# A change to a kernel

A Trainium2 kernel in Tile for eight cores. Each change is traced through the code before it is run; then its result is given, and at the end why.

## The inputs

From the reference program:

~~~python
kernel_name = 'mk_recurrent_d1_jaxref_r2_9564ea'
_drawn_inputs = setup_float32
def setup_float32(seed: int=0):
    np.random.seed(seed)
    _w = jnp.asarray
    def _L0_attn_setup():
        import jax, jax.numpy as jnp
        import numpy as np
        D_MODEL = 1024
        N_HEADS = 16
        HEAD_DIM = D_MODEL // N_HEADS
        SCALE = HEAD_DIM ** (-0.5)
        key = jax.random.key(0)
        ks = jax.random.split(key, 9)
        B, L, D = (4, 2048, D_MODEL)
        s = 1.0 / np.sqrt(D)
        inp = {'x': jax.random.normal(ks[0], (B, L, D), dtype=jnp.float32)}
        inp['Wq'] = jax.random.normal(ks[1], (D, D), dtype=jnp.float32) * s
        inp['bq'] = jnp.zeros((D,), dtype=jnp.float32)
        inp['Wk'] = jax.random.normal(ks[2], (D, D), dtype=jnp.float32) * s
        inp['bk'] = jnp.zeros((D,), dtype=jnp.float32)
        inp['Wv'] = jax.random.normal(ks[3], (D, D), dtype=jnp.float32) * s
        inp['bv'] = jnp.zeros((D,), dtype=jnp.float32)
        inp['Wo'] = jax.random.normal(ks[4], (D, D), dtype=jnp.float32) * s
        inp['bo'] = jnp.zeros((D,), dtype=jnp.float32)
        return inp
    _L0_attn_in = _L0_attn_setup()
    def _L0_ffn_setup():
        import jax, jax.numpy as jnp
        import numpy as np
        E = 8
        K = 2
        CAP = 256
        H = 1024
        F = 4096
        key = jax.random.key(0)
        ks = jax.random.split(key, 6)
        inp = {'hidden_states': jax.random.normal(ks[0], (2, 512, H), jnp.float32), 'router_w': jax.random.normal(ks[1], (E, H), jnp.float32) * (0.01 / np.sqrt(H)), 'w1': jax.random.normal(ks[2], (F, H), jnp.float32) * (1.0 / np.sqrt(H)), 'b1': jax.random.normal(ks[3], (F,), jnp.float32) * 0.01, 'w2': jax.random.normal(ks[4], (H, F), jnp.float32) * (1.0 / np.sqrt(F)), 'b2': jax.random.normal(ks[5], (H,), jnp.float32) * 0.01}
        return inp
    _L0_ffn_in = _L0_ffn_setup()
    _d = {'L0_attn_x': _L0_attn_in['x'], 'L0_attn_Wq': _L0_attn_in['Wq'], 'L0_attn_bq': _L0_attn_in['bq'], 'L0_attn_Wk': _L0_attn_in['Wk'], 'L0_attn_bk': _L0_attn_in['bk'], 'L0_attn_Wv': _L0_attn_in['Wv'], 'L0_attn_bv': _L0_attn_in['bv'], 'L0_attn_Wo': _L0_attn_in['Wo'], 'L0_attn_bo': _L0_attn_in['bo'], 'L0_ffn_router_w': _L0_ffn_in['router_w'], 'L0_ffn_w1': _L0_ffn_in['w1'], 'L0_ffn_b1': _L0_ffn_in['b1'], 'L0_ffn_w2': _L0_ffn_in['w2'], 'L0_ffn_b2': _L0_ffn_in['b2']}
    _x0 = _d['L0_attn_x']
    _d['L0_attn_x'] = jax.random.normal(jax.random.fold_in(jax.random.key(0), 1), (4, 1024, 1024), dtype=_x0.dtype)
    del _x0
    return _d
def setup_float32(seed=0):
    import zlib
    import numpy as np
    out = dict(_drawn_inputs(seed))
    spreads = {'L0_attn_bq': (0.0, 0.432),
     'L0_attn_bk': (0.0, 0.333),
     'L0_attn_bv': (0.0, 0.1),
     'L0_attn_bo': (0.0, 2.0)}
    factors = {'L0_ffn_b1': 8.0, 'L0_ffn_b2': 8.0}
    for name, (base, spread) in spreads.items():
        noise = np.random.default_rng([zlib.crc32(name.encode()), seed]).standard_normal(out[name].shape)
        drawn = base * np.exp(spread * noise) if base else spread * noise
        out[name] = jnp.asarray(drawn.astype(out[name].dtype))
    for name, factor in factors.items():
        out[name] = (out[name] * factor).astype(out[name].dtype)
    return out
def setup_inputs():
    return {k: jnp.asarray(v).astype(jnp.bfloat16) for k, v in setup_float32(0).items()}
~~~

## The kernel

This version passes the check below.

~~~python
import contextlib
import concourse.bass as bass
from concourse import mybir
from concourse.masks import make_identity, make_upper_triangular
ACT = mybir.ActivationFunctionType
ALU = mybir.AluOpType
AX = mybir.AxisListType
BF = mybir.dt.bfloat16
F32 = mybir.dt.float32
U32 = mybir.dt.uint32
I32 = mybir.dt.int32
ALL8 = ("core_a", "core_b", "hbm")
GROUPS = [list(range(8))]
NB = 4
D = 1024
CAP = 256.0
NT = 32
NQ = 4
NG = 2
H = 512
def input_shard_spec():
    return {
        "L0_attn_Wq": (ALL8, None),
        "L0_attn_Wk": (ALL8, None),
        "L0_attn_Wv": (ALL8, None),
        "L0_attn_Wo": ("hbm", None),
        "L0_attn_bq": (ALL8,),
        "L0_attn_bk": (ALL8,),
        "L0_attn_bv": (ALL8,),
        "L0_attn_bo": ("hbm",),
        "L0_ffn_w1": (ALL8, None),
        "L0_ffn_b1": (ALL8,),
        "L0_ffn_w2": (None, ALL8),
        "L0_ffn_b2": ("hbm",),
    }
def kernel(tc, ins, outs):
    nc = tc.nc
    out = outs[0]
    x = ins["L0_attn_x"]
    xrows = x[:, :, :].rearrange("b l d -> (b l) d")
    xhalf = x[:, :, :].rearrange("b l (h d) -> (b l h) d", h=2)
    orows = out[:, :, :].rearrange("b l d -> (b l) d")
    pid_s = nc.sync.partition_id()
    pid_v = nc.vector.partition_id()
    kvd = nc.dram_tensor("kvd", [NB * D, 128], BF)
    TT = nc.vector.tensor_tensor
    TS = nc.vector.tensor_scalar
    STT = nc.vector.scalar_tensor_tensor
    COPY = nc.vector.tensor_copy
    MM = nc.tensor.matmul
    def after(inst, dep):
        tc.add_manual_dep(inst.ins, dep.ins.name, mybir.DependencyInfo(
            mybir.DependencyClass.Sync, mybir.DependencyReason.DATA), reason="pace")
        return inst
    with (
        tc.sbuf_pool(name="const", bufs=1) as cp,
        tc.sbuf_pool(name="big", bufs=1) as bp,
        tc.sbuf_pool(name="work", bufs=2) as wp,
        tc.psum_pool(name="ps", bufs=2) as pp,
        contextlib.ExitStack() as early,
        contextlib.ExitStack() as late,
        tc.manual_schedule(engines={mybir.EngineType.PE, mybir.EngineType.DVE,
                                    mybir.EngineType.Activation, mybir.EngineType.Pool}),
    ):
        ep = early.enter_context(tc.sbuf_pool(name="early", bufs=1))
        rwn = ep.tile([8, D], BF, name="rwn")
        nc.scalar.dma_start(out=rwn[:], in_=ins["L0_ffn_router_w"][:, :])
        wnat = {n: ep.tile([128, D], BF, name="n_" + n) for n in ("Wk", "Wv", "Wq")}
        nc.scalar.dma_start(out=wnat["Wk"][:], in_=ins["L0_attn_Wk"][:, :])
        xs = ep.tile([128, NB, D], BF, name="xs")
        for b in range(NB):
            nc.sync.dma_start(out=xs[:, b, :], in_=x[b, bass.ds(pid_s * 128, 128), :])
        nc.sync.dma_start(out=wnat["Wv"][:], in_=ins["L0_attn_Wv"][:, :])
        bias_b = cp.tile([128, 7], BF, name="bias_b")
        for i, n in enumerate(("bq", "bk", "bv")):
            nc.sync.dma_start(out=bias_b[:, i:i + 1], in_=ins["L0_attn_" + n][:].rearrange("(p o) -> p o", o=1))
        nc.sync.dma_start(
            out=bias_b[:, 3:7], in_=ins["L0_ffn_b1"][:].rearrange("(t p) -> p t", p=128),
            allow_slow_non_contiguous=True)
        w1n = ep.tile([128, 4, D], BF, name="w1n")
        w2n = ep.tile([128, 8, 512], BF, name="w2n")
        won = ep.tile([128, 4, D], BF, name="won")
        bob = cp.tile([128, H], BF, name="bob")
        b2b = cp.tile([128, H], BF, name="b2b")
        ident = cp.tile([128, 128], BF, name="ident")
        make_identity(nc, ident[:])
        ones = cp.tile([128, 128], BF, name="ones")
        nc.vector.memset(ones[:], 1.0)
        triu = cp.tile([128, 128], BF, name="triu")
        make_upper_triangular(nc, triu[:])
        trim = cp.tile([128, 128], BF, name="trim")
        nc.gpsimd.tensor_tensor(out=trim[:], in0=triu[:], in1=ones[:], op=ALU.subtract)
        iota = cp.tile([128, 128], BF, name="iota")
        nc.gpsimd.iota(iota[:], [[1, 128]], base=0, channel_multiplier=0, allow_small_or_imprecise_dtypes=True)
        iota8 = cp.tile([128, 8], F32, name="iota8")
        nc.gpsimd.iota(iota8[:], [[1, 8]], base=0, channel_multiplier=0, allow_small_or_imprecise_dtypes=True)
        iotp = cp.tile([128, 1], F32, name="iotp")
        nc.gpsimd.iota(iotp[:], [[0, 1]], base=0, channel_multiplier=1, allow_small_or_imprecise_dtypes=True)
        iott = cp.tile([128, NT], F32, name="iott")
        nc.gpsimd.iota(iott[:], [[1, NT]], base=0, channel_multiplier=0, allow_small_or_imprecise_dtypes=True)
        iotL = cp.tile([128, 4, 16], BF, name="iotL")
        nc.gpsimd.iota(iotL[:], [[0, 4], [1, 16]], base=1, channel_multiplier=0, allow_small_or_imprecise_dtypes=True)
        iotc = cp.tile([128, 4, 2], F32, name="iotc")
        nc.gpsimd.iota(iotc[:], [[0, 4], [1, 2]], base=0, channel_multiplier=0, allow_small_or_imprecise_dtypes=True)
        mhalf = cp.tile([128, 1], F32, name="mhalf")
        nc.vector.memset(mhalf[:], -0.5)
        onesf = cp.tile([128, H], BF, name="onesf")
        nc.vector.memset(onesf[:], 1.0)
        segm = ep.tile([128, 16, NT], BF, name="segm")
        nc.gpsimd.memset(segm[:], 1.0)
        nc.gpsimd.memset(segm[:, :, 0:1], 0.0)
        def blocks(ap, n=8):
            return [ap[:, k * 128:(k + 1) * 128] for k in range(n)]
        def transpose8(dst, srcs, eng):
            ps = pp.tile([128, 8, 128], BF, name="tps", bufs=2)
            for j, s in enumerate(srcs):
                nc.tensor.transpose(ps[:, j, :], s, ident[:])
            if eng == "A":
                return nc.scalar.copy(dst, ps[:, 0:len(srcs), :])
            return COPY(out=dst, in_=ps[:, 0:len(srcs), :])
        def ln_part(xt, h, st6=None):
            if st6 is None:
                st6 = wp.tile([128, 2, 6], F32, name="st6")
            nc.vector.bn_stats(out=st6[:, h, :], in_=xt[:, h * 512:(h + 1) * 512])
            return st6
        def ln_stats(xt, stat, rstd, st6=None):
            if st6 is None:
                st6 = ln_part(xt, 0)
            ln_part(xt, 1, st6)
            nc.vector.bn_aggr(out=stat, in_=st6[:])
            TS(out=rstd, in0=stat[:, 1:2], scalar1=1e-5, scalar2=None, op0=ALU.add)
            nc.gpsimd.tensor_tensor(out=rstd, in0=rstd, in1=mhalf[:], op=ALU.pow)
        def ln_apply(xt, stat, rstd):
            xn = wp.tile([128, D], BF, name="xn")
            TS(out=xn[:], in0=xt, scalar1=stat[:, 0:1], scalar2=rstd, op0=ALU.subtract, op1=ALU.mult)
            return xn
        def exchange(dst, src, stream, **kw):
            with tc.collective(replica_groups=GROUPS, shared_outs=[dst], shared_ins=[],
                               sems=1, stream=stream) as cc:
                (recv,) = cc.sems
                inc = cc.remote_dma_broadcast_einops(dst, src, remote_sem=recv, **kw)
                return cc.wait_inc(recv, inc, acquire=[dst], acquire_for_writing=[])
        stat = ep.tile([128, NB, 2], F32, name="stat")
        rstd = ep.tile([128, NB], F32, name="rstd")
        lps = pp.tile([128, NB + 1, 8], F32, name="sm", bufs=1)
        rT = {}
        xnb = {}
        xT = {}
        def raw_T(b, eng):
            rT[b] = ep.tile([128, 8, 128], BF, name="rT", bufs=2)
            transpose8(rT[b][:], blocks(xs[:, b, :]), eng)
        def logits(b):
            for k in range(8):
                MM(lps[:, b, :], lhsT=rT[b][:, k, :], rhs=rwT[:, k, :], start=(k == 0), stop=(k == 7))
        def normalize(b):
            xnb[b] = ln_apply(xs[:, b, :], stat[:, b, :], rstd[:, b:b + 1])
        def send_x(b, eng):
            xo = wp.tile([128, 8, 128], BF, name="xo", bufs=2)
            ev = transpose8(xo[:], blocks(xnb[b]), eng)
            xT[b] = bp.tile([128, 8, 8, 128], BF, name=f"xT{b}", tag="xT", bufs=4)
            exchange(xT[b][:], xo[:], "x", repeat="R p k t -> S p R k t")
            return ev
        ln_stats(xs[:, 0, :], stat[:, 0, :], rstd[:, 0:1])
        part = ln_part(xs[:, 1, :], 0)
        normalize(0)
        ln_stats(xs[:, 1, :], stat[:, 1, :], rstd[:, 1:2], part)
        rwT = ep.tile([128, 8, 8], BF, name="rwT")
        rps = pp.tile([128, 8, 8], BF, name="tps", bufs=2)
        for k in range(8):
            nc.tensor.transpose(rps[:, k, :], rwn[:, k * 128:(k + 1) * 128], ident[:8, :8])
        nc.scalar.copy(rwT[:], rps[:])
        raw_T(0, "A")
        for k in range(8):
            MM(lps[:, NB, :], lhsT=ones[:], rhs=rwT[:, k, :], start=(k == 0), stop=(k == 7))
        send_x(0, "V")
        raw_T(1, "A")
        logits(0)
        ln_stats(xs[:, 2, :], stat[:, 2, :], rstd[:, 2:3])
        raw_T(2, "A")
        logits(1)
        ln_stats(xs[:, 3, :], stat[:, 3, :], rstd[:, 3:4])
        raw_T(3, "A")
        logits(2)
        logits(3)
        lraw = ep.tile([128, NB + 1, 8], F32, name="lraw")
        COPY(out=lraw[:], in_=lps[:])
        lg = ep.tile([128, NB, 8], F32, name="lg")
        top = ep.tile([128, NB, 8], F32, name="top")
        idx = ep.tile([128, NB, 8], U32, name="idx")
        pay = ep.tile([128, NB, 4], F32, name="pay")
        ex4 = ep.tile([128, NB, 8], F32, name="ex4")
        se = ep.tile([128, NB], F32, name="se")
        TT(out=lg[:], in0=lraw[:, NB:NB + 1, :].to_broadcast([128, NB, 8]),
           in1=stat[:, :, 0:1].to_broadcast([128, NB, 8]), op=ALU.mult)
        TT(out=lg[:], in0=lraw[:, 0:NB, :], in1=lg[:], op=ALU.subtract)
        TT(out=lg[:], in0=lg[:], in1=rstd[:].unsqueeze(2).to_broadcast([128, NB, 8]), op=ALU.mult)
        for b in range(NB):
            nc.vector.max(out=top[:, b, :], in_=lg[:, b, :])
        TT(out=ex4[:], in0=top[:], in1=top[:, :, 0:1].to_broadcast([128, NB, 8]), op=ALU.subtract)
        nc.scalar.activation(ex4[:], ex4[:], ACT.Exp)
        for b in range(NB):
            nc.vector.max_index(out=idx[:, b, :], in_max=top[:, b, :], in_values=lg[:, b, :])
        COPY(out=pay[:, :, 0:2], in_=idx[:, :, 0:2])
        nc.vector.tensor_reduce(out=se[:], in_=ex4[:], axis=AX.X, op=ALU.add)
        nc.vector.reciprocal(out=se[:], in_=se[:])
        TT(out=pay[:, :, 2:4], in0=ex4[:, :, 0:2], in1=se[:].unsqueeze(2).to_broadcast([128, NB, 2]), op=ALU.mult)
        pall = ep.tile([128, 8, NB, 4], F32, name="pall")
        exchange(pall[:], pay[:], "r", repeat="R p b v -> S p R b v")
        wT = {}
        def make_wT(n, eng):
            wT[n] = cp.tile([128, 8, 128], BF, name="T_" + n)
            return transpose8(wT[n][:], blocks(wnat[n]), eng)
        make_wT("Wk", "A")
        make_wT("Wv", "A")
        bias = cp.tile([128, 7], F32, name="bias")
        COPY(out=bias[:], in_=bias_b[:])
        normalize(1)
        send_x(1, "V")
        carry = cp.tile([128, NB], F32, name="carry")
        phk = {}
        kvs = {}
        def proj(w, xt, half):
            ps = pp.tile([128, 512], F32, name="mm", bufs=3)
            for k in range(8):
                MM(ps[:], lhsT=wT[w][:, k, :], rhs=xt[:, half * 4:half * 4 + 4, k, :],
                   start=(k == 0), stop=(k == 7))
            return ps
        def phi(ps, col):
            ex = wp.tile([128, 512], BF, name="phe")
            nc.scalar.activation(ex[:], ps[:], ACT.Exp, bias=bias[:, col:col + 1])
            re = wp.tile([128, 512], BF, name="phr")
            act = nc.scalar.activation(re[:], ps[:], ACT.Relu, bias=bias[:, col:col + 1])
            ph = wp.tile([128, 512], BF, name="ph")
            STT(out=ph[:], in0=ex[:], scalar=1.0, in1=re[:], op0=ALU.min, op1=ALU.add)
            return ph, act
        def k_half(b, half):
            phk[b, half], act = phi(proj("Wk", xT[b], half), 1)
            return act
        def v_half(b, half):
            psv = proj("Wv", xT[b], half)
            kv = wp.tile([128, H], F32, name="kv")
            STT(out=kv[:], in0=psv[:], scalar=bias[:, 2:3], in1=phk[b, half][:], op0=ALU.add, op1=ALU.mult,
                accum_out=carry[:, b:b + 1] if half == 0 else None)
            kvs[b, half] = wp.tile([128, H], BF, name="kvs")
            return nc.vector.tensor_tensor_scan(
                out=kvs[b, half][:], data0=onesf[:], data1=kv[:],
                initial=(0.0 if half == 0 else carry[:, b:b + 1]), op0=ALU.mult, op1=ALU.add)
        def kv_store(b, half):
            ps = pp.tile([128, 4, 128], BF, name="kps", bufs=1)
            for j in range(4):
                nc.tensor.transpose(ps[:, j, :], kvs[b, half][:, j * 128:(j + 1) * 128], ident[:])
            kvt = wp.tile([128, 4, 128], BF, name="kvt")
            nc.scalar.copy(kvt[:], ps[:])
            r0 = b * D + half * H
            nc.sync.dma_start(out=kvd[r0:r0 + H, :].rearrange("(j p) c -> p j c", p=128), in_=kvt[:])
        a00 = k_half(0, 0)
        for ft in range(4):
            after(nc.sync.dma_start(out=w1n[:, ft, :], in_=ins["L0_ffn_w1"][ft * 128:(ft + 1) * 128, :]), a00)
        after(nc.sync.dma_start(out=wnat["Wq"][:], in_=ins["L0_attn_Wq"][:, :]), a00)
        pe = ep.tile([128, 4, NT], F32, name="pe")
        COPY(out=pe[:].rearrange("p v (b r) -> p v b r", r=8), in_=pall[:].rearrange("p r b v -> p v b r"))
        oh = ep.tile([128, 16, NT], BF, name="oh")
        for j in range(2):
            TT(out=oh[:, j * 8:(j + 1) * 8, :], in0=iota8[:].unsqueeze(2).to_broadcast([128, 8, NT]),
               in1=pe[:, j, :].unsqueeze(1).to_broadcast([128, 8, NT]), op=ALU.is_equal)
        run = ep.tile([128, 16, NT], BF, name="run")
        nc.vector.tensor_tensor_scan(
            out=run[:].rearrange("p a t -> p (a t)"), data0=segm[:].rearrange("p a t -> p (a t)"),
            data1=oh[:].rearrange("p a t -> p (a t)"), initial=0.0, op0=ALU.mult, op1=ALU.add)
        v_half(0, 0)
        pos = pp.tile([128, 16, NT], F32, name="sm", bufs=1)
        MM(pos[:], lhsT=trim[:], rhs=oh[:], start=True, stop=False)
        MM(pos[:], lhsT=ones[:], rhs=run[:], start=False, stop=False)
        MM(pos[:, 8:16, :], lhsT=ones[:], rhs=run[:, 0:8, NT - 1:NT].to_broadcast([128, 8, NT]),
           start=False, stop=True)
        kp = ep.tile([128, 16, NT], BF, name="kp")
        STT(out=kp[:], in0=pos[:], scalar=CAP, in1=oh[:], op0=ALU.is_le, op1=ALU.mult)
        kj = ep.tile([128, 2, NT], F32, name="kj")
        nc.vector.tensor_reduce(
            out=kj[:], in_=kp[:].rearrange("p (j e) t -> p j t e", j=2), axis=AX.X, op=ALU.add)
        kept = ep.tile([128, NT], BF, name="kept")
        TT(out=kept[:], in0=kj[:, 0, :], in1=kj[:, 1, :], op=ALU.max)
        krun = ep.tile([128, NT], BF, name="krun")
        nc.vector.tensor_tensor_scan(
            out=krun[:], data0=onesf[:, :NT], data1=kept[:], initial=0.0, op0=ALU.mult, op1=ALU.add)
        k_half(0, 1)
        kv_store(0, 0)
        pk = pp.tile([128, 2, NT], F32, name="sm", bufs=1)
        MM(pk[:, 0, :], lhsT=trim[:], rhs=kept[:], start=True, stop=False)
        MM(pk[:, 0, :], lhsT=ones[:], rhs=krun[:], start=False, stop=True)
        MM(pk[:, 1, :], lhsT=ones[:], rhs=kept[:], start=True, stop=True)
        si = ep.tile([128, 3, NT], I32, name="si")
        STT(out=si[:, 0, :], in0=pk[:, 0, :], scalar=127.0, in1=kept[:], op0=ALU.add, op1=ALU.mult)
        TS(out=si[:, 1, :], in0=si[:, 0, :], scalar1=127, scalar2=None, op0=ALU.bitwise_and)
        TS(out=si[:, 2, :], in0=si[:, 0, :], scalar1=7, scalar2=None, op0=ALU.arith_shift_right)
        def mine(ap):
            return ap.rearrange("p (b r) -> p b r", r=8)[:, :, bass.ds(pid_v, 1)]
        hif = ep.tile([128, NB, 1], F32, name="hif")
        COPY(out=hif[:], in_=mine(si[:, 1, :]))
        lof = ep.tile([128, NB, 1], F32, name="lof")
        COPY(out=lof[:], in_=mine(si[:, 2, :]))
        til = ep.tile([128, NB, 1], F32, name="til")
        TS(out=til[:], in0=mine(iott[:]), scalar1=1.0, scalar2=None, op0=ALU.add)
        pj = ep.tile([128, 2, NT], F32, name="pj")
        TT(out=pj[:], in0=kj[:], in1=pe[:, 2:4, :], op=ALU.mult)
        ptok = ep.tile([128, NB, 1], F32, name="ptok")
        TT(out=ptok[:], in0=mine(pj[:, 0, :]), in1=mine(pj[:, 1, :]), op=ALU.add)
        rhsB = ep.tile([128, NB, 3, 16], BF, name="rhsB")
        ohl = ep.tile([128, NB, 16], BF, name="ohl")
        TT(out=ohl[:], in0=iotL[:], in1=lof[:].to_broadcast([128, NB, 16]), op=ALU.is_equal)
        TS(out=rhsB[:, :, 0, :], in0=ohl[:], scalar1=iotp[:, 0:1], scalar2=None, op0=ALU.mult)
        TT(out=rhsB[:, :, 1, :], in0=ohl[:], in1=til[:].to_broadcast([128, NB, 16]), op=ALU.mult)
        TT(out=rhsB[:, :, 2, :], in0=ohl[:], in1=ptok[:].to_broadcast([128, NB, 16]), op=ALU.mult)
        ohh = ep.tile([128, NB, 128], BF, name="ohh")
        for b in range(NB):
            TS(out=ohh[:, b, :], in0=iota[:], scalar1=hif[:, b, 0:1], scalar2=None, op0=ALU.is_equal)
        fl = ep.tile([128, 2, NT], F32, name="fl")
        STT(out=fl[:, 0, :], in0=pk[:, 1, :], scalar=0.0, in1=iott[:], op0=ALU.is_gt, op1=ALU.mult)
        TS(out=fl[:, 1, :], in0=pk[:, 1, :], scalar1=128.0, scalar2=64.0, op0=ALU.is_ge, op1=ALU.mult)
        v_half(0, 1)
        pl = pp.tile([128, 48], F32, name="sm", bufs=1)
        for b in range(NB):
            MM(pl[:], lhsT=ohh[:, b, :], rhs=rhsB[:, b, :, :], start=(b == 0), stop=(b == NB - 1))
        slo = ep.tile([128, 48], BF, name="slo")
        COPY(out=slo[:], in_=pl[:])
        sla = ep.tile([128, 8, 48], BF, name="sla")
        exchange(sla[:], slo[:], "r", repeat="R p v -> S p R v")
        k_half(1, 0)
        kv_store(0, 1)
        sl = ep.tile([128, 3, 16], F32, name="sl")
        nc.vector.tensor_reduce(out=sl[:].rearrange("p v s -> p (v s)"),
                                in_=sla[:].rearrange("p r v -> p v r"), axis=AX.X, op=ALU.add)
        tokf = ep.tile([128, 16], F32, name="tokf")
        STT(out=tokf[:], in0=sl[:, 1, :], scalar=128.0, in1=sl[:, 0, :], op0=ALU.mult, op1=ALU.add)
        tokc = ep.tile([128, 16], F32, name="tokc")
        TS(out=tokc[:], in0=tokf[:], scalar1=-128.0, scalar2=0.0, op0=ALU.add, op1=ALU.max)
        own = ep.tile([128, NG, 1], U32, name="own")
        COPY(out=own[:], in_=tokc[:].rearrange("p (g r) -> p g r", g=NG)[:, :, bass.ds(pid_v, 1)])
        xg = [ep.tile([128, D], BF, name=f"xg{g}") for g in range(NG)]
        gat = []
        for g in range(NG):
            gat.append(nc.gpsimd.indirect_dma_start(
                out=xg[g][:], out_offset=None, in_=xrows,
                in_offset=bass.IndirectOffsetOnAxis(ap=own[:, g, :], axis=0)))
        ix2 = ep.tile([128, 16, 2], F32, name="ix2")
        STT(out=ix2[:], in0=tokc[:].unsqueeze(2).to_broadcast([128, 16, 2]), scalar=2.0,
            in1=iotc[:, 0:1, :].to_broadcast([128, 16, 2]), op0=ALU.mult, op1=ALU.add)
        own2 = cp.tile([128, NQ, 1], U32, name="own2")
        COPY(out=own2[:], in_=ix2[:].rearrange("p (q j) c -> p q (j c)", q=NQ)[:, :, bass.ds(pid_v, 1)])
        hp2 = ep.tile([128, 16, 2], F32, name="hp2")
        TS(out=hp2[:], in0=sl[:, 2, :].unsqueeze(2).to_broadcast([128, 16, 2]),
           scalar1=0.5, scalar2=None, op0=ALU.mult)
        hp = cp.tile([128, NQ, 1], F32, name="hp")
        COPY(out=hp[:], in_=hp2[:].rearrange("p (q j) c -> p q (j c)", q=NQ)[:, :, bass.ds(pid_v, 1)])
        tok = cp.tile([128, 16], U32, name="tok")
        COPY(out=tok[:], in_=tokc[:])
        toks = cp.tile([128, 16], U32, name="toks")
        tk2 = ep.tile([128, 16], F32, name="tk2")
        TS(out=tk2[:], in0=sl[:, 1, :], scalar1=0.5, scalar2=32768.0, op0=ALU.is_lt, op1=ALU.mult)
        STT(out=toks[:], in0=tokf[:], scalar=-128.0, in1=tk2[:], op0=ALU.add, op1=ALU.add)
        TT(out=fl[:, 1, :], in0=fl[:, 1, :], in1=iott[:], op=ALU.add)
        flm = ep.tile([128, 2], F32, name="flm")
        nc.vector.tensor_reduce(out=flm[:, 0:1], in_=fl[:, 0, :], axis=AX.X, op=ALU.max)
        nc.vector.tensor_reduce(out=flm[:, 1:2], in_=fl[:, 1, :], axis=AX.X, op=ALU.min)
        fli = cp.tile([128, 2], I32, name="fli")
        COPY(out=fli[:], in_=flm[:])
        normalize(2)
        send_x(2, "V")
        v_half(1, 0)
        k_half(1, 1)
        kv_store(1, 0)
        gstat = cp.tile([128, NG, 2], F32, name="gstat")
        grstd = cp.tile([128, NG], F32, name="grstd")
        gT = []
        def norm_g(g):
            ln_stats(xg[g][:], gstat[:, g, :], grstd[:, g:g + 1])
            return ln_apply(xg[g][:], gstat[:, g, :], grstd[:, g:g + 1])
        def send_g(g, xn):
            xo = wp.tile([128, 8, 128], BF, name="xo", bufs=2)
            ev = transpose8(xo[:], blocks(xn), "V")
            gT.append(bp.tile([128, 8, 8, 128], BF, name=f"gT{g}", tag="xT", bufs=4))
            exchange(gT[g][:], xo[:], "x", repeat="R p k t -> S p R k t")
            return ev
        xn = norm_g(0)
        v_half(1, 1)
        send_g(0, xn)
        kv_store(1, 1)
        make_wT("Wq", "A")
        k_half(2, 0)
        w1T = cp.tile([128, 4, 8, 128], BF, name="w1T")
        ev = send_g(1, norm_g(1))
        after(nc.sync.dma_start(out=w2n[:], in_=ins["L0_ffn_w2"][:, :].rearrange("(t p) f -> p t f", p=128)), ev)
        v_half(2, 0)
        for ft in range(4):
            ev = transpose8(w1T[:, ft, :, :], blocks(w1n[:, ft, :]), "AV"[ft % 2])
        after(nc.sync.dma_start(out=won[:], in_=ins["L0_attn_Wo"][:, :].rearrange("(t p) d -> p t d", p=128)), ev)
        after(nc.sync.dma_start(out=bob[:], in_=ins["L0_attn_bo"][:].partition_broadcast(128)), ev)
        after(nc.sync.dma_start(out=b2b[:], in_=ins["L0_ffn_b2"][:].partition_broadcast(128)), ev)
        normalize(3)
        send_x(3, "V")
        kv_store(2, 0)
        last = nc.values_load(fli[0:1, 0:1], min_val=0, max_val=NT - 1,
                              skip_runtime_bounds_check_because="a tile index from a max over 0..31")
        def kv_half(b, half):
            k_half(b, half)
            v_half(b, half)
            kv_store(b, half)
        with tc.If(last >= 20):
            kv_half(2, 1)
            with tc.If(last >= 24):
                kv_half(3, 0)
                with tc.If(last >= 28):
                    kv_half(3, 1)
        first = nc.sync.value_load(fli[0:1, 1:2], min_val=0, max_val=127)
        copies = iter(range(NT))
        def copy_tile(dep):
            t = next(copies, None)
            if t is not None:
                after(nc.sync.dma_start(
                    out=orows[t * 128:(t + 1) * 128, :], in_=xrows[t * 128:(t + 1) * 128, :], cond=(first <= t)), dep)
        w2T = cp.tile([128, 4, D], BF, name="w2T")
        for hh in range(4):
            ps = pp.tile([128, 4, 2, 128], BF, name="tps", bufs=2)
            for ft in range(4):
                for j in range(2):
                    nc.tensor.transpose(ps[:, ft, j, :], w2n[:, 2 * hh + j, ft * 128:(ft + 1) * 128], ident[:])
            o = w2T[:, :, hh * 256:(hh + 1) * 256]
            if hh % 2:
                COPY(out=o, in_=ps[:].rearrange("p f j h -> p f (j h)"))
            else:
                nc.scalar.copy(o, ps[:].rearrange("p f j h -> p f (j h)"))
        woT = cp.tile([128, 8, H], BF, name="woT")
        for et in range(4):
            transpose8(woT[:, :, et * 128:(et + 1) * 128], blocks(won[:, et, :]), "AV"[et % 2])
        early.close()
        lp = late.enter_context(tc.sbuf_pool(name="late", bufs=1, reuse_waits="tile"))
        xf = [lp.tile([128, H], BF, name=f"xf{q}") for q in range(NQ)]
        kvg, pq, ctr, hT, s2 = {}, {}, {}, {}, {}
        def gather_kv(g):
            kvg[g] = lp.tile([128, 8, 128], BF, name="kvg", bufs=2)
            for r in range(8):
                nc.gpsimd.indirect_dma_start(
                    out=kvg[g][:, r, :], out_offset=None, in_=kvd[:, :],
                    in_offset=bass.IndirectOffsetOnAxis(ap=tok[:, g * 8 + r:g * 8 + r + 1], axis=0))
        def gather_x(q):
            nc.gpsimd.indirect_dma_start(
                out=xf[q][:], out_offset=None, in_=xhalf,
                in_offset=bass.IndirectOffsetOnAxis(ap=own2[:, q, :], axis=0))
        def q_proj(g):
            pq[g] = [phi(proj("Wq", gT[g], half), 0)[0] for half in range(2)]
        def context(g):
            kps = pp.tile([128, 8, 128], BF, name="tps", bufs=2)
            for r in range(8):
                nc.tensor.transpose(kps[:, r, :], kvg[g][:, r, :], ident[:])
            ctx = lp.tile([128, 4, 2, 2, 128], BF, name="ctx")
            for half in range(2):
                STT(out=ctx[:, :, 0, half, :], in0=kps[:, half * 4:half * 4 + 4, :], scalar=0.125,
                    in1=pq[g][half][:].rearrange("p (r t) -> p r t", t=128), op0=ALU.mult, op1=ALU.mult)
            nc.gpsimd.tensor_copy(out=ctx[:, :, 1, :, :], in_=ctx[:, :, 0, :, :])
            ctr[g] = lp.tile([128, 8, 2, 128], BF, name="ctr", bufs=2)
            exchange(ctr[g][:], ctx[:].rearrange("p j c h t -> p (j c) h t"), "c",
                     rearrange="R p S h t -> S p R h t")
        def ffn1(q):
            hT[q] = lp.tile([128, 4, H], BF, name="hT", bufs=2)
            for ft in range(4):
                ps = pp.tile([128, 512], F32, name="mm", bufs=3)
                for k in range(8):
                    MM(ps[:], lhsT=w1T[:, ft, k, :], rhs=gT[q // 2][:, (q % 2) * 4:(q % 2) * 4 + 4, k, :],
                       start=(k == 0), stop=(k == 7))
                act = nc.scalar.activation(hT[q][:, ft, :], ps[:], ACT.Gelu, bias=bias[:, 3 + ft:4 + ft])
                copy_tile(act)
        def ffn2(q):
            yt = lp.tile([128, 4, 2, H], BF, name="yt", bufs=2)
            for j in range(4):
                for c in range(2):
                    ps = pp.tile([128, 512], F32, name="mm", bufs=3)
                    for ft in range(4):
                        MM(ps[:], lhsT=hT[q][:, ft, j * 128:(j + 1) * 128], rhs=w2T[:, ft, c * H:c * H + H],
                           start=(ft == 0), stop=(ft == 3))
                    if c:
                        ev = COPY(out=yt[:, j, c, :], in_=ps[:])
                    else:
                        ev = nc.scalar.copy(yt[:, j, c, :], ps[:])
                    copy_tile(ev)
            yr = lp.tile([128, 8, H], BF, name="yr", bufs=2)
            exchange(yr[:], yt[:].rearrange("p j c e -> p (j c) e"), "y", rearrange="R p S e -> S p R e")
            return yr
        def out_proj(q):
            sps = pp.tile([128, H], F32, name="sps", bufs=1)
            for r in range(8):
                MM(sps[:], lhsT=ctr[q // 2][:, r, q % 2, :], rhs=woT[:, r, :], start=(r == 0), stop=(r == 7))
            s2[q] = lp.tile([128, H], F32, name="s2", bufs=2)
            TT(out=s2[q][:], in0=sps[:], in1=bob[:], op=ALU.add)
        def finish(q, yr):
            TT(out=yr[:, 0:4, :], in0=yr[:, 0:4, :], in1=yr[:, 4:8, :], op=ALU.add)
            TT(out=yr[:, 0:2, :], in0=yr[:, 0:2, :], in1=yr[:, 2:4, :], op=ALU.add)
            f = lp.tile([128, H], F32, name="f")
            TT(out=f[:], in0=yr[:, 0, :], in1=yr[:, 1, :], op=ALU.add)
            TT(out=f[:], in0=f[:], in1=b2b[:], op=ALU.add)
            th = lp.tile([128, H], F32, name="th")
            nc.scalar.activation(th[:], f[:], ACT.Tanh, scale=hp[:, q, 0:1])
            STT(out=f[:], in0=th[:], scalar=1.0, in1=f[:], op0=ALU.add, op1=ALU.mult)
            STT(out=f[:], in0=f[:], scalar=hp[:, q, 0:1], in1=s2[q][:], op0=ALU.mult, op1=ALU.mult)
            res = lp.tile([128, H], BF, name="res", bufs=2)
            TT(out=res[:], in0=f[:], in1=xf[q][:], op=ALU.add)
            og = lp.tile([128, 8, H], BF, name="og", bufs=2)
            exchange(og[:], res[:], "o", repeat="R p e -> S p R e")
            return og
        def scatter(q, og):
            for j in range(4):
                sc = nc.gpsimd.indirect_dma_start(
                    out=orows, out_offset=bass.IndirectOffsetOnAxis(
                        ap=toks[:, q * 4 + j:q * 4 + j + 1], axis=0),
                    in_=og[:, 2 * j:2 * j + 2, :].rearrange("p c e -> p (c e)"), in_offset=None,
                    bounds_check=NB * D - 1, oob_is_err=False)
                tc.declare_no_dep(sc.ins, group="scatter", reason="distinct rows")
                tc.add_to_no_dep_group("scatter", sc.ins)
        q_proj(0)
        gather_kv(0)
        ffn1(0)
        context(0)
        gather_x(0)
        gather_x(1)
        y0 = ffn2(0)
        q_proj(1)
        gather_kv(1)
        ffn1(1)
        context(1)
        out_proj(0)
        gather_x(2)
        gather_x(3)
        o0 = finish(0, y0)
        y1 = ffn2(1)
        out_proj(1)
        ffn1(2)
        scatter(0, o0)
        o1 = finish(1, y1)
        out_proj(2)
        y2 = ffn2(2)
        scatter(1, o1)
        ffn1(3)
        out_proj(3)
        o2 = finish(2, y2)
        y3 = ffn2(3)
        scatter(2, o2)
        o3 = finish(3, y3)
        scatter(3, o3)
~~~

## The check

Each version is built for the chip and then run in the instruction-level simulator with its race detector on. The run must end, and the outputs must be finite and agree with the reference within bounds. A version can fail by a data race, a semaphore race, a deadlock, NaN or inf, wrong values, a read of memory that it has not written, or a refusal by the build. The simulator fills memory that was never written with NaN and refuses most reads of bytes that still belong to an earlier tile. Tile gives a tile its slot at its first write; tiles of one tag take their slots in the order in which the code first writes them, while other ready work may be reordered; a deadlock over slots is found when the kernel is built.

## Change 1, to the kernel above

~~~diff
--- before.py
+++ after.py
@@ -233,13 +233,24 @@
             ph = wp.tile([128, 512], BF, name="ph")
             STT(out=ph[:], in0=ex[:], scalar=1.0, in1=re[:], op0=ALU.min, op1=ALU.add)
             return ph, act
+        psk = {}
+        def k_proj(b, half):
+            psk[b, half] = proj("Wk", xT[b], half)
+        def k_phi(b, half):
+            phk[b, half], act = phi(psk[b, half], 1)
+            return act
         def k_half(b, half):
-            phk[b, half], act = phi(proj("Wk", xT[b], half), 1)
-            return act
+            k_proj(b, half)
+            return k_phi(b, half)
         def v_half(b, half):
-            psv = proj("Wv", xT[b], half)
+            v_proj(b, half)
+            v_sum(b, half)
+        psv = {}
+        def v_proj(b, half):
+            psv[b, half] = proj("Wv", xT[b], half)
+        def v_sum(b, half):
             kv = wp.tile([128, H], F32, name="kv")
-            STT(out=kv[:], in0=psv[:], scalar=bias[:, 2:3], in1=phk[b, half][:], op0=ALU.add, op1=ALU.mult,
+            STT(out=kv[:], in0=psv[b, half][:], scalar=bias[:, 2:3], in1=phk[b, half][:], op0=ALU.add, op1=ALU.mult,
                 accum_out=carry[:, b:b + 1] if half == 0 else None)
             kvs[b, half] = wp.tile([128, H], BF, name="kvs")
             return nc.vector.tensor_tensor_scan(
@@ -253,10 +264,6 @@
             nc.scalar.copy(kvt[:], ps[:])
             r0 = b * D + half * H
             nc.sync.dma_start(out=kvd[r0:r0 + H, :].rearrange("(j p) c -> p j c", p=128), in_=kvt[:])
-        a00 = k_half(0, 0)
-        for ft in range(4):
-            after(nc.sync.dma_start(out=w1n[:, ft, :], in_=ins["L0_ffn_w1"][ft * 128:(ft + 1) * 128, :]), a00)
-        after(nc.sync.dma_start(out=wnat["Wq"][:], in_=ins["L0_attn_Wq"][:, :]), a00)
         pe = ep.tile([128, 4, NT], F32, name="pe")
         COPY(out=pe[:].rearrange("p v (b r) -> p v b r", r=8), in_=pall[:].rearrange("p r b v -> p v b r"))
         oh = ep.tile([128, 16, NT], BF, name="oh")
@@ -267,7 +274,13 @@
         nc.vector.tensor_tensor_scan(
             out=run[:].rearrange("p a t -> p (a t)"), data0=segm[:].rearrange("p a t -> p (a t)"),
             data1=oh[:].rearrange("p a t -> p (a t)"), initial=0.0, op0=ALU.mult, op1=ALU.add)
-        v_half(0, 0)
+        ev1 = k_half(0, 0)
+        for ft in range(4):
+            after(nc.sync.dma_start(out=w1n[:, ft, :], in_=ins["L0_ffn_w1"][ft * 128:(ft + 1) * 128, :]), ev1)
+        after(nc.sync.dma_start(out=wnat["Wq"][:], in_=ins["L0_attn_Wq"][:, :]), ev1)
+        for i in range(4):
+            after(nc.sync.dma_start(out=w2n[:, 2 * i:2 * i + 2, :], in_=ins["L0_ffn_w2"][i * 256:(i + 1) * 256, :].rearrange(
+                "(t p) f -> p t f", p=128)), ev1)
         pos = pp.tile([128, 16, NT], F32, name="sm", bufs=1)
         MM(pos[:], lhsT=trim[:], rhs=oh[:], start=True, stop=False)
         MM(pos[:], lhsT=ones[:], rhs=run[:], start=False, stop=False)
@@ -283,8 +296,7 @@
         krun = ep.tile([128, NT], BF, name="krun")
         nc.vector.tensor_tensor_scan(
             out=krun[:], data0=onesf[:, :NT], data1=kept[:], initial=0.0, op0=ALU.mult, op1=ALU.add)
-        k_half(0, 1)
-        kv_store(0, 0)
+        v_proj(0, 0)
         pk = pp.tile([128, 2, NT], F32, name="sm", bufs=1)
         MM(pk[:, 0, :], lhsT=trim[:], rhs=kept[:], start=True, stop=False)
         MM(pk[:, 0, :], lhsT=ones[:], rhs=krun[:], start=False, stop=True)
@@ -317,7 +329,7 @@
         fl = ep.tile([128, 2, NT], F32, name="fl")
         STT(out=fl[:, 0, :], in0=pk[:, 1, :], scalar=0.0, in1=iott[:], op0=ALU.is_gt, op1=ALU.mult)
         TS(out=fl[:, 1, :], in0=pk[:, 1, :], scalar1=128.0, scalar2=64.0, op0=ALU.is_ge, op1=ALU.mult)
-        v_half(0, 1)
+        k_proj(0, 1)
         pl = pp.tile([128, 48], F32, name="sm", bufs=1)
         for b in range(NB):
             MM(pl[:], lhsT=ohh[:, b, :], rhs=rhsB[:, b, :, :], start=(b == 0), stop=(b == NB - 1))
@@ -325,8 +337,11 @@
         COPY(out=slo[:], in_=pl[:])
         sla = ep.tile([128, 8, 48], BF, name="sla")
         exchange(sla[:], slo[:], "r", repeat="R p v -> S p R v")
-        k_half(1, 0)
-        kv_store(0, 1)
+        v_sum(0, 0)
+        k_phi(0, 1)
+        v_proj(0, 1)
+        kv_store(0, 0)
+        k_proj(1, 0)
         sl = ep.tile([128, 3, 16], F32, name="sl")
         nc.vector.tensor_reduce(out=sl[:].rearrange("p v s -> p (v s)"),
                                 in_=sla[:].rearrange("p r v -> p v r"), axis=AX.X, op=ALU.add)
@@ -364,11 +379,12 @@
         nc.vector.tensor_reduce(out=flm[:, 1:2], in_=fl[:, 1, :], axis=AX.X, op=ALU.min)
         fli = cp.tile([128, 2], I32, name="fli")
         COPY(out=fli[:], in_=flm[:])
-        normalize(2)
-        send_x(2, "V")
-        v_half(1, 0)
+        v_sum(0, 1)
+        k_phi(1, 0)
+        v_proj(1, 0)
+        kv_store(0, 1)
         k_half(1, 1)
-        kv_store(1, 0)
+        v_sum(1, 0)
         gstat = cp.tile([128, NG, 2], F32, name="gstat")
         grstd = cp.tile([128, NG], F32, name="grstd")
         gT = []
@@ -382,42 +398,23 @@
             exchange(gT[g][:], xo[:], "x", repeat="R p k t -> S p R k t")
             return ev
         xn = norm_g(0)
-        v_half(1, 1)
+        v_proj(1, 1)
+        kv_store(1, 0)
         send_g(0, xn)
+        v_sum(1, 1)
+        make_wT("Wq", "A")
+        w1T = cp.tile([128, 4, 8, 128], BF, name="w1T")
+        for ft in range(4):
+            transpose8(w1T[:, ft, :, :], blocks(w1n[:, ft, :]), "AV"[ft % 2])
         kv_store(1, 1)
-        make_wT("Wq", "A")
-        k_half(2, 0)
-        w1T = cp.tile([128, 4, 8, 128], BF, name="w1T")
+        normalize(2)
+        send_x(2, "V")
         ev = send_g(1, norm_g(1))
-        after(nc.sync.dma_start(out=w2n[:], in_=ins["L0_ffn_w2"][:, :].rearrange("(t p) f -> p t f", p=128)), ev)
-        v_half(2, 0)
-        for ft in range(4):
-            ev = transpose8(w1T[:, ft, :, :], blocks(w1n[:, ft, :]), "AV"[ft % 2])
         after(nc.sync.dma_start(out=won[:], in_=ins["L0_attn_Wo"][:, :].rearrange("(t p) d -> p t d", p=128)), ev)
         after(nc.sync.dma_start(out=bob[:], in_=ins["L0_attn_bo"][:].partition_broadcast(128)), ev)
         after(nc.sync.dma_start(out=b2b[:], in_=ins["L0_ffn_b2"][:].partition_broadcast(128)), ev)
         normalize(3)
         send_x(3, "V")
-        kv_store(2, 0)
-        last = nc.values_load(fli[0:1, 0:1], min_val=0, max_val=NT - 1,
-                              skip_runtime_bounds_check_because="a tile index from a max over 0..31")
-        def kv_half(b, half):
-            k_half(b, half)
-            v_half(b, half)
-            kv_store(b, half)
-        with tc.If(last >= 20):
-            kv_half(2, 1)
-            with tc.If(last >= 24):
-                kv_half(3, 0)
-                with tc.If(last >= 28):
-                    kv_half(3, 1)
-        first = nc.sync.value_load(fli[0:1, 1:2], min_val=0, max_val=127)
-        copies = iter(range(NT))
-        def copy_tile(dep):
-            t = next(copies, None)
-            if t is not None:
-                after(nc.sync.dma_start(
-                    out=orows[t * 128:(t + 1) * 128, :], in_=xrows[t * 128:(t + 1) * 128, :], cond=(first <= t)), dep)
         w2T = cp.tile([128, 4, D], BF, name="w2T")
         for hh in range(4):
             ps = pp.tile([128, 4, 2, 128], BF, name="tps", bufs=2)
@@ -429,12 +426,13 @@
                 COPY(out=o, in_=ps[:].rearrange("p f j h -> p f (j h)"))
             else:
                 nc.scalar.copy(o, ps[:].rearrange("p f j h -> p f (j h)"))
-        woT = cp.tile([128, 8, H], BF, name="woT")
-        for et in range(4):
-            transpose8(woT[:, :, et * 128:(et + 1) * 128], blocks(won[:, et, :]), "AV"[et % 2])
-        early.close()
-        lp = late.enter_context(tc.sbuf_pool(name="late", bufs=1, reuse_waits="tile"))
-        xf = [lp.tile([128, H], BF, name=f"xf{q}") for q in range(NQ)]
+        first = nc.sync.value_load(fli[0:1, 1:2], min_val=0, max_val=127)
+        copies = iter(range(NT - 1, -1, -1))
+        def copy_tile(dep):
+            t = next(copies, None)
+            if t is not None:
+                after(nc.sync.dma_start(
+                    out=orows[t * 128:(t + 1) * 128, :], in_=xrows[t * 128:(t + 1) * 128, :], cond=(first <= t)), dep)
         kvg, pq, ctr, hT, s2 = {}, {}, {}, {}, {}
         def gather_kv(g):
             kvg[g] = lp.tile([128, 8, 128], BF, name="kvg", bufs=2)
@@ -456,12 +454,13 @@
             for half in range(2):
                 STT(out=ctx[:, :, 0, half, :], in0=kps[:, half * 4:half * 4 + 4, :], scalar=0.125,
                     in1=pq[g][half][:].rearrange("p (r t) -> p r t", t=128), op0=ALU.mult, op1=ALU.mult)
-            nc.gpsimd.tensor_copy(out=ctx[:, :, 1, :, :], in_=ctx[:, :, 0, :, :])
+            COPY(out=ctx[:, :, 1, :, :], in_=ctx[:, :, 0, :, :])
             ctr[g] = lp.tile([128, 8, 2, 128], BF, name="ctr", bufs=2)
             exchange(ctr[g][:], ctx[:].rearrange("p j c h t -> p (j c) h t"), "c",
                      rearrange="R p S h t -> S p R h t")
         def ffn1(q):
-            hT[q] = lp.tile([128, 4, H], BF, name="hT", bufs=2)
+            if q:
+                hT[q] = lp.tile([128, 4, H], BF, name="hT", bufs=1) if q % 2 else hT[0]
             for ft in range(4):
                 ps = pp.tile([128, 512], F32, name="mm", bufs=3)
                 for k in range(8):
@@ -515,13 +514,35 @@
                     bounds_check=NB * D - 1, oob_is_err=False)
                 tc.declare_no_dep(sc.ins, group="scatter", reason="distinct rows")
                 tc.add_to_no_dep_group("scatter", sc.ins)
+        hT[0] = cp.tile([128, 4, H], BF, name="hT0")
         q_proj(0)
+        ffn1(0)
+        k_half(2, 0)
+        v_half(2, 0)
+        woT = cp.tile([128, 8, H], BF, name="woT")
+        for et in range(4):
+            transpose8(woT[:, :, et * 128:(et + 1) * 128], blocks(won[:, et, :]), "AV"[et % 2])
+        kv_store(2, 0)
+        last = nc.values_load(fli[0:1, 0:1], min_val=0, max_val=NT - 1,
+                              skip_runtime_bounds_check_because="a tile index from a max over 0..31")
+        def kv_half(b, half):
+            k_half(b, half)
+            v_half(b, half)
+            kv_store(b, half)
+        with tc.If(last >= 20):
+            kv_half(2, 1)
+            with tc.If(last >= 24):
+                kv_half(3, 0)
+                with tc.If(last >= 28):
+                    kv_half(3, 1)
+        early.close()
+        lp = late.enter_context(tc.sbuf_pool(name="late", bufs=1, reuse_waits="tile"))
+        xf = [lp.tile([128, H], BF, name=f"xf{q}") for q in range(NQ)]
         gather_kv(0)
-        ffn1(0)
-        context(0)
+        y0 = ffn2(0)
         gather_x(0)
         gather_x(1)
-        y0 = ffn2(0)
+        context(0)
         q_proj(1)
         gather_kv(1)
         ffn1(1)
~~~

### Trace

1. The diff, hunk by hunk.
- Hunk 1: `k_half` is split into `k_proj` and `k_phi`, and `v_half` into `v_proj` and `v_sum`. Tags touched: PSUM `mm` (3 slots) and work tags `phe`, `phr`, `ph`, `kv`, `kvs` (2 slots each).
- Hunks 2 and 3: `k_half(0, 0)` moves after the `run` scan. The loads of `w1n` and `Wq` are now paced by `ev1`, and `w2n` is loaded in four pieces.
- Hunks 4 to 6: the `v_proj(0, 0)`, `k_proj(0, 1)`, `v_sum(0, 0)`, `k_phi(0, 1)`, `v_proj(0, 1)`, `kv_store(0, 0)`, `k_proj(1, 0)` order is new.
- Hunk 7: `normalize(2)`/`send_x(2)` leave this place; batch 0 half 1 and batch 1 work is staggered.
- Hunk 8: `w1T` is built earlier, x2 is sent between g0 and g1 (tag `xT`, 4 slots), and the batch 2 work, `last` and the `If` blocks are removed here.
- Hunk 9: `woT`, `early.close()`, `lp` and `xf` are removed here; `copies` runs from 31 down to 0.
- Hunk 10: the copy of ctx goes to the Vector engine; `hT[0]` becomes a const tile, and `hT` in `lp` has one slot.
- Hunk 11: `q_proj(0)`, `ffn1(0)`, then `k_half(2, 0)`, `v_half(2, 0)`, `woT`, `kv_store(2, 0)`, the `If` blocks, `early.close()`, `lp`, `gather_kv(0)`, `ffn2(0)`, `context(0)`.

2. Names. `v_half` calls `v_proj` and `v_sum`, defined just below it, and its first call is `v_half(2, 0)`, much later. `psk` and `psv` are filled by `k_proj`/`v_proj` before each reader. `v_half` now returns None, but no caller uses a return value. These close.

3. PSUM tag `mm`, 3 slots. k(0,0) takes 0, v(0,0) takes 1, k(0,1) takes 2. The next tile, v(0,1), needs slot 0, released by `k_phi(0, 0)` inside `k_half(0, 0)`. k(1,0) needs slot 1, released by `v_sum(0, 0)`, which precedes it. v(1,0) needs slot 2, released by `k_phi(0, 1)`. k(1,1) needs slot 0, released by `v_sum(0, 1)`. v(1,1) needs slot 1, released by `k_phi(1, 0)`. Every release precedes its taker in code order, so this closes.

4. Tag `xT`, 4 slots. The order is x0, x1, g0, x2, g1, x3. g1 takes x0's slot, last read by `v_proj(0, 1)`; x3 takes x1's slot, last read by `v_proj(1, 1)`. Both reads are earlier in the code. Closes.

5. Load of `w2n`. Piece i covers rows i*256 to i*256+255 as `(t p) f`, so t is 0..1 and goes to `w2n[:, 2i:2i+2, :]`. With i = 3 this is rows 768..1023 into blocks 6 and 7. All 1024 rows are covered before the `w2T` transposes. Closes.

6. Space. In the late phase `hT` shrinks from 8192 to 4096 bytes per partition and `hT0` adds 4096 in const, so the sum is unchanged. In the early phase only 4096 bytes are added: `early` is about 60 KB against about 84 KB for `late`, so that phase is far from the peak. Closes.

7. `hT`. `ffn1(0)` writes `hT[0]`, the const tile. At q = 1 and 3 the one-slot `lp` tile is used; at q = 2 the conditional gives `hT[0]` again. `ffn2(0)` reads it before `ffn1(2)` writes it, and `ffn2(1)` reads slot `hT` before `ffn1(3)`. Tile orders these accesses. Closes.

8. ctx copy on the Vector engine: bf16 SBUF to SBUF, same partitions, disjoint bytes. Legal.

9. Tag `ph` in the work pool. The line is `ph = wp.tile([128, 512], BF, name="ph")` in `wp`, declared with `bufs=2`. Users in first-write order: k(0,0), k(0,1), k(1,0), k(1,1), then `q_proj(0)` half 0 and half 1, then `k_half(2, 0)`.
- k(1,0) takes slot 0 after `v_sum(0, 0)`. k(1,1) takes slot 1 after `v_sum(0, 1)`. Both are earlier, so these close.
- `q_proj(0)` half 0 takes slot 0 after `v_sum(1, 0)`, and half 1 takes slot 1 after `v_sum(1, 1)`. These close too.

10. Question: when are the two `q_proj(0)` tiles freed? They are kept by `pq[g] = [phi(proj("Wq", gT[g], half), 0)[0] for half in range(2)]`, and their only reader is in `context(0)`: `in1=pq[g][half][:].rearrange("p (r t) -> p r t", t=128)`. In the old order no `phi` stood between `q_proj(0)` and `context(0)`; `ffn1(0)` uses Gelu and no `ph` tile. In the new order `k_half(2, 0)` stands between them and calls `phi` at once.

11. Follow the seventh `ph` tile. Both slots hold `pq[0][0]` and `pq[0][1]`. The write `STT(out=ph[:], in0=ex[:], scalar=1.0, in1=re[:], ...)` for k(2,0) needs slot 0, hence the end of the `pq[0][0]` read in `context(0)`. That read is a Vector instruction placed later. The Vector engine is listed in `tc.manual_schedule(engines=...)`, so it keeps the code's order; its queue is strict FIFO as the Trainium skill's TensorE page states. The earlier instruction waits for a later one in the same queue.

12. Could another order escape it? `context(0)` transposes `kvg[0]`, filled by `gather_kv(0)` from `kvd[:, :]`. That gather must follow the store of `kv_store(2, 0)` into `kvd`, which needs `kvs[2, 0]`, which needs `phk[2, 0]`, the very tile that waits for its slot. So the cycle exists through data as well: ph(2,0) waits on context(0), context(0) on the gather, the gather on the store, the store on ph(2,0). No reordering removes it.

13. Could `phe` or `phr` be blocked too? Each is read by the STT of its own `phi`, so they recycle. Only `ph` is held.

14. Remaining places. The conditional blocks take further `ph` tiles in the same span and would meet the same held slots. `copies` reversed still covers tiles 0..31: `ffn1(0)` issues 31..28, and later calls in `ffn1`/`ffn2` exceed the remaining 28. `early.close()` follows the `woT` transposes, the last readers of `won`. `lp` is bound before its first use, since `ffn1(0)` takes no `lp` tile. These close.

15. Weighing. The slot cycle on `ph` holds on every schedule and is met when slots are assigned, before any simulated value exists. No space or operand fault was found that would come ahead of it. The forecast is that the build finds a deadlock: `k_half(2, 0)` waits for a `ph` slot that only `context(0)` frees.

Verdict before the run: it deadlocks (chance of passing: 3 in 100).

### Result

The version deadlocked.

~~~text
concourse.bass_interp.DeadlockException: Deadlock detected!
Tile ph_916 (needed by I-917, InstTensorScalarPtr from kernel.py::234) is waiting for a slot of tag 'ph' (without tag= or offset=, a tile's tag is its name) of pool 'work' (bufs=2); all of that tag's slots are held by ph_842, ph_857.
If the tiles on a line above must be live at the same time, raise bufs= for their tag or give some of them another tag.
Core 0, ins I-928, InstTensorScalarPtr from kernel.py::253 deadlocked waiting for instruction I-917, InstTensorScalarPtr from kernel.py::234 to complete in instruction I-928
Core 0, ins I-930, InstTensorScalarPtr from kernel.py::256 deadlocked waiting for instruction I-928, InstTensorScalarPtr from kernel.py::253 to complete in instruction I-930
Core 0, ins I-951, InstTensorCopy from kernel.py::120 deadlocked waiting for instruction I-930, InstTensorScalarPtr from kernel.py::256 to start in instruction I-951
Core 0, ins I-971, InstTensorCopy from kernel.py::120 deadlocked waiting for instruction I-951, InstTensorCopy from kernel.py::120 to start in instruction I-971
Core 0, ins I-973, InstMatmult from kernel.py::262 deadlocked waiting for instruction I-930, InstTensorScalarPtr from kernel.py::256 to complete in instruction I-973
Core 0, ins I-974, InstMatmult from kernel.py::262 deadlocked waiting for instruction I-930, InstTensorScalarPtr from kernel.py::256 to complete in instruction I-974
Core 0, ins I-974, InstMatmult from kernel.py::262 deadlocked waiting for instruction I-973, InstMatmult from kernel.py::262 to start in instruction I-974
Core 0, ins I-975, InstMatmult from kernel.py::262 deadlocked waiting for instruction I-973, InstMatmult from kernel.py::262 to start in instruction I-975
Core 0, ins I-975, InstMatmult from kernel.py::262 deadlocked waiti
~~~

## Trying a fix

Steps 10 to 12 found this: `ph_916`, written by I-917 at line 234 for `k_half(2, 0)`, waits while `ph_842` and `ph_857` hold both slots for `context(0)`. Moving `q_proj(0)` below the `If` blocks cures it without 2048 more bytes in `work`, which would not fit.

~~~diff
--- before.py
+++ after.py
@@ -516,5 +516,4 @@
                 tc.add_to_no_dep_group("scatter", sc.ins)
         hT[0] = cp.tile([128, 4, H], BF, name="hT0")
-        q_proj(0)
         ffn1(0)
         k_half(2, 0)
@@ -539,4 +538,5 @@
         lp = late.enter_context(tc.sbuf_pool(name="late", bufs=1, reuse_waits="tile"))
         xf = [lp.tile([128, H], BF, name=f"xf{q}") for q in range(NQ)]
+        q_proj(0)
         gather_kv(0)
         y0 = ffn2(0)
~~~

All batch 2 and 3 `ph` tiles are now read by their own `v_sum` before `q_proj(0)` takes the two slots, and `context(0)` frees them before `q_proj(1)`. `gT[0]` keeps its `xT` slot until `ffn1(1)`, and no bytes are added. The remaining risk is a fault that the deadlock hid, in the reversed copies or the single `hT` slot of `late`; recounting these shows none. Chance of passing: 83 in 100.

The patched version passed the check.

The run confirms that the move removes the slot cycle and that nothing behind it fails the check; the patched version was not run on a chip. The patch cures the fault. It gives up the early `q_proj(0)`, before `k_half(2, 0)`; `ffn1(0)` stays there. The message names two other ways: raise `bufs=` for `ph`, or give the `pq` tiles another tag. Two slots of a separate tag take 2048 bytes per partition more, while a third `ph` slot takes 1024. That 2048 bytes "would not fit" is not shown by any message or run.

## Why change 1 failed

The rule is the tile-slot rule of the check: a new tile of a tag waits until one of the tiles that hold its `bufs` slots has had its last read. Change 1 put `k_half(2, 0)` between the writes of the two `pq[0]` tiles and their read in `context(0)`. The kernel before it was protected because batch 2 and the `If` blocks came ahead of `q_proj(0)`, and no `phi` call stood between it and `context(0)`.

On a chip. The build stops while the instructions are being ordered, so no program exists and nothing reaches a chip.

The trace in hindsight. The forecast of a deadlock was right, by the right cause. Steps 9 to 11 decided it: two slots, two held query tiles, a seventh `ph` write, and the freeing read behind it in Vector order.

Step 12 rightly finds that the cycle also runs through `kvd`, so moving `context(0)` alone ahead of `k_half(2, 0)` cannot help. Its close, "No reordering removes it", is too wide: the patched version only moves `q_proj(0)` below the `If` blocks, and it passes. The cycle holds while both `q_proj(0)` tiles are written before the `ph` tile of `k_half(2, 0)`.

The deadlock itself did not test the closed doubt on the reversed copies. The patched version leaves those lines alone and passes, so they hold for the check's inputs.

To carry over. When a call that writes a tile of some tag comes to stand between the first write and the last read of other tiles of that tag, count every tile of the tag alive in that span against `bufs`, and check whether the freeing read comes later in engine order or depends on the new call.
